# Second-layer biased attention: separate full-precision staging buffers for the x and mix turns, and a reordered 32-step schedule for x, qk, mix and stack events

A Trainium2 kernel in raw Bass, reviewed for correctness before it was run.

## The reference

~~~python
import numpy as np
import jax
import jax.numpy as jnp
def _softmax(x, axis=-1):
    return jax.nn.softmax(x, axis=axis)
def _gelu(x):
    return jax.nn.gelu(x, approximate=True)
def _silu(x):
    return jax.nn.silu(x)
def _sigmoid(x):
    return jax.nn.sigmoid(x)
def _layernorm(x, axis=-1, eps=1e-05):
    m = jnp.mean(x, axis=axis, keepdims=True)
    v = jnp.var(x, axis=axis, keepdims=True)
    return (x - m) / jnp.sqrt(v + eps)
def _scatter_add(tgt, idx, src, axis=0):
    return tgt.at[idx].add(src)
def _segment_sum(src, seg, n):
    return jax.ops.segment_sum(src, seg, n)
kernel_name = 'mk_prb_d2_jaxref_r4_18b752'
def setup_inputs(seed: int=0):
    np.random.seed(seed)
    _w = jnp.asarray
    def _L0_attn_setup():
        import jax, jax.numpy as jnp
        import numpy as np
        DIM = 256
        N_HEADS = 16
        HEAD_DIM = DIM // N_HEADS
        D_LATENT = 64
        B, T = (1, 1024)
        key = jax.random.key(seed)
        ks = jax.random.split(key, 6)
        s = 0.02
        return {'x': jax.random.normal(ks[0], (B, T, DIM), dtype=jnp.float32), 'W_DKV': jax.random.normal(ks[1], (DIM, D_LATENT), dtype=jnp.float32) * s, 'W_UK': jax.random.normal(ks[2], (D_LATENT, DIM), dtype=jnp.float32) * s, 'W_UV': jax.random.normal(ks[3], (D_LATENT, DIM), dtype=jnp.float32) * s, 'W_UQ': jax.random.normal(ks[4], (DIM, DIM), dtype=jnp.float32) * s, 'W_O': jax.random.normal(ks[5], (DIM, DIM), dtype=jnp.float32) * s}
    _L0_attn_in = _L0_attn_setup()
    def _L0_ffn_setup():
        import jax, jax.numpy as jnp
        import numpy as np
        D_IN, D_HID = (256, 1024)
        def _ternary(key, shape):
            return jax.random.randint(key, shape, -1, 2).astype(jnp.float32)
        def _tlin(x, w, s):
            return jnp.einsum('bsi,oi->bso', x, w) * s
        key = jax.random.key(seed)
        ks = jax.random.split(key, 12)
        inv = lambda fan: 1.0 / np.sqrt(fan).astype(np.float32)
        return {'x': jax.random.normal(ks[0], (4, 512, D_IN), dtype=jnp.float32), 'w1_w': _ternary(ks[1], (D_HID, D_IN)), 'w1_s': jax.random.uniform(ks[2], (D_HID,), dtype=jnp.float32) * inv(D_IN), 'w2_w': _ternary(ks[3], (D_HID, D_IN)), 'w2_s': jax.random.uniform(ks[4], (D_HID,), dtype=jnp.float32) * inv(D_IN), 'h1_w': _ternary(ks[5], (D_HID, D_HID)), 'h1_s': jax.random.uniform(ks[6], (D_HID,), dtype=jnp.float32) * inv(D_HID), 'h2_w': _ternary(ks[7], (D_HID, D_HID)), 'h2_s': jax.random.uniform(ks[8], (D_HID,), dtype=jnp.float32) * inv(D_HID), 'w3_w': _ternary(ks[9], (D_IN, D_HID)), 'w3_s': jax.random.uniform(ks[10], (D_IN,), dtype=jnp.float32) * inv(D_HID)}
    _L0_ffn_in = _L0_ffn_setup()
    def _L1_attn_setup():
        import jax, jax.numpy as jnp
        import numpy as np
        DIM = 256
        HEADS = 16
        HEAD_DIM = DIM // HEADS
        NUM_FILTERS = 4
        NUM_TAPS = 101
        RES = 128
        def _fir_fft(c, sig):
            R = sig.shape[0]
            L = R + c.shape[0] - 1
            out = jnp.fft.ifft(jnp.fft.fft(sig, n=L) * jnp.fft.fft(c, n=L)).real
            return out[:R]
        key = jax.random.key(seed)
        ks = jax.random.split(key, 5)
        B, S = (2, 512)
        x = jax.random.normal(ks[0], (B, S, DIM), dtype=jnp.float32)
        Wqkv = jax.random.normal(ks[1], (3 * DIM, DIM), dtype=jnp.float32) * DIM ** (-0.5)
        Wout = jax.random.normal(ks[2], (DIM, DIM), dtype=jnp.float32) * DIM ** (-0.5)
        Wpos = jax.random.normal(ks[3], (HEADS, NUM_FILTERS), dtype=jnp.float32) * 0.5
        coeffs = jax.random.normal(ks[4], (NUM_FILTERS, NUM_TAPS), dtype=jnp.float32) * 0.05
        return {'x': x, 'Wqkv': Wqkv, 'Wout': Wout, 'Wpos': Wpos, 'coeffs': coeffs}
    _L1_attn_in = _L1_attn_setup()
    def _L1_ffn_setup():
        import jax, jax.numpy as jnp
        import numpy as np
        DM, NE, ES, ESZ = (256, 16, 4, 64)
        BATCH, SEQ = (8, 512)
        key = jax.random.key(seed)
        k = jax.random.split(key, 5)
        scale = 0.02
        return {'x': jax.random.normal(k[0], (BATCH, SEQ, DM), dtype=jnp.float32), 'controller': jax.random.normal(k[1], (DM, NE, ES), dtype=jnp.float32) * scale, 'f1': jax.random.normal(k[2], (DM, NE, ES, ESZ), dtype=jnp.float32) * scale, 'f2': jax.random.normal(k[3], (NE, ES, ESZ, DM), dtype=jnp.float32) * scale, 'bias': jax.random.normal(k[4], (NE, ES, ESZ), dtype=jnp.float32) * scale}
    _L1_ffn_in = _L1_ffn_setup()
    _d = {'L0_attn_x': _L0_attn_in['x'], 'L0_attn_W_DKV': _L0_attn_in['W_DKV'], 'L0_attn_W_UK': _L0_attn_in['W_UK'], 'L0_attn_W_UV': _L0_attn_in['W_UV'], 'L0_attn_W_UQ': _L0_attn_in['W_UQ'], 'L0_attn_W_O': _L0_attn_in['W_O'], 'L0_ffn_w1_w': _L0_ffn_in['w1_w'], 'L0_ffn_w1_s': _L0_ffn_in['w1_s'], 'L0_ffn_w2_w': _L0_ffn_in['w2_w'], 'L0_ffn_w2_s': _L0_ffn_in['w2_s'], 'L0_ffn_h1_w': _L0_ffn_in['h1_w'], 'L0_ffn_h1_s': _L0_ffn_in['h1_s'], 'L0_ffn_h2_w': _L0_ffn_in['h2_w'], 'L0_ffn_h2_s': _L0_ffn_in['h2_s'], 'L0_ffn_w3_w': _L0_ffn_in['w3_w'], 'L0_ffn_w3_s': _L0_ffn_in['w3_s'], 'L1_attn_Wqkv': _L1_attn_in['Wqkv'], 'L1_attn_Wout': _L1_attn_in['Wout'], 'L1_attn_Wpos': _L1_attn_in['Wpos'], 'L1_attn_coeffs': _L1_attn_in['coeffs'], 'L1_ffn_controller': _L1_ffn_in['controller'], 'L1_ffn_f1': _L1_ffn_in['f1'], 'L1_ffn_f2': _L1_ffn_in['f2'], 'L1_ffn_bias': _L1_ffn_in['bias']}
    _x0 = _d['L0_attn_x']
    _d['L0_attn_x'] = jax.random.normal(jax.random.fold_in(jax.random.key(seed), 1), (8, 512, 256), dtype=_x0.dtype)
    del _x0
    return _d
def reference(L0_attn_x, L0_attn_W_DKV, L0_attn_W_UK, L0_attn_W_UV, L0_attn_W_UQ, L0_attn_W_O, L0_ffn_w1_w, L0_ffn_w1_s, L0_ffn_w2_w, L0_ffn_w2_s, L0_ffn_h1_w, L0_ffn_h1_s, L0_ffn_h2_w, L0_ffn_h2_s, L0_ffn_w3_w, L0_ffn_w3_s, L1_attn_Wqkv, L1_attn_Wout, L1_attn_Wpos, L1_attn_coeffs, L1_ffn_controller, L1_ffn_f1, L1_ffn_f2, L1_ffn_bias):
    def _L0_attn_ref(x, W_DKV, W_UK, W_UV, W_UQ, W_O):
        import jax, jax.numpy as jnp
        import numpy as np
        DIM = 256
        N_HEADS = 16
        HEAD_DIM = DIM // N_HEADS
        D_LATENT = 64
        B, T = (1, 1024)
        b, t, d = x.shape
        h, hd = (N_HEADS, HEAD_DIM)
        c_kv = x @ W_DKV
        k = (c_kv @ W_UK).reshape(b, t, h, hd)
        v = (c_kv @ W_UV).reshape(b, t, h, hd)
        q = (x @ W_UQ).reshape(b, t, h, hd)
        scale = 1.0 / jnp.sqrt(jnp.asarray(hd, x.dtype))
        scores = jnp.einsum('bqhd,bkhd->bhqk', q, k) * scale
        causal = jnp.tril(jnp.ones((t, t), dtype=bool))
        scores = jnp.where(causal, scores, jnp.asarray(-jnp.inf, scores.dtype))
        probs = jax.nn.softmax(scores, axis=-1)
        ctx = jnp.einsum('bhqk,bkhd->bqhd', probs, v).reshape(b, t, d)
        return ctx @ W_O
    def _L0_ffn_ref(x, w1_w, w1_s, w2_w, w2_s, h1_w, h1_s, h2_w, h2_s, w3_w, w3_s):
        import jax, jax.numpy as jnp
        import numpy as np
        D_IN, D_HID = (256, 1024)
        def _ternary(key, shape):
            return jax.random.randint(key, shape, -1, 2).astype(jnp.float32)
        def _tlin(x, w, s):
            return jnp.einsum('bsi,oi->bso', x, w) * s
        h = jax.nn.silu(_tlin(x, w1_w, w1_s)) * _tlin(x, w2_w, w2_s)
        h = jax.nn.gelu(_tlin(h, h1_w, h1_s), approximate=False)
        h = jax.nn.gelu(_tlin(h, h2_w, h2_s), approximate=False)
        return _tlin(h, w3_w, w3_s)
    def _L1_attn_ref(x, Wqkv, Wout, Wpos, coeffs):
        import jax, jax.numpy as jnp
        import numpy as np
        DIM = 256
        HEADS = 16
        HEAD_DIM = DIM // HEADS
        NUM_FILTERS = 4
        NUM_TAPS = 101
        RES = 128
        def _fir_fft(c, sig):
            R = sig.shape[0]
            L = R + c.shape[0] - 1
            out = jnp.fft.ifft(jnp.fft.fft(sig, n=L) * jnp.fft.fft(c, n=L)).real
            return out[:R]
        B, S, D = x.shape
        scale = HEAD_DIM ** (-0.5)
        proto = jnp.linspace(0.0, 1.0, RES).astype(x.dtype)
        table = jax.vmap(_fir_fft, in_axes=(0, None))(coeffs, proto).T
        r = jnp.arange(S)
        rel = jnp.abs(r[None, :] - r[:, None]).astype(jnp.float32) / max(S - 1, 1)
        idx = jnp.clip(jnp.round(rel * (RES - 1)).astype(jnp.int32), 0, RES - 1)
        pos_feat = table[idx]
        pos_bias = jnp.einsum('ijf,hf->hij', pos_feat, Wpos)
        qkv = jnp.einsum('bsd,ed->bse', x, Wqkv)
        q, k, v = jnp.split(qkv, 3, axis=-1)
        q = q.reshape(B, S, HEADS, HEAD_DIM)
        k = k.reshape(B, S, HEADS, HEAD_DIM)
        v = v.reshape(B, S, HEADS, HEAD_DIM)
        logits = jnp.einsum('bihd,bjhd->bhij', q, k) * scale + pos_bias[None]
        attn = jax.nn.softmax(logits, axis=-1)
        out = jnp.einsum('bhij,bjhd->bihd', attn, v).reshape(B, S, D)
        return jnp.einsum('bsd,ed->bse', out, Wout)
    def _L1_ffn_ref(x, controller, f1, f2, bias):
        import jax, jax.numpy as jnp
        import numpy as np
        DM, NE, ES, ESZ = (256, 16, 4, 64)
        BATCH, SEQ = (8, 512)
        ne = controller.shape[1]
        d = x.shape[-1]
        grouped = x.reshape(x.shape[:-2] + (-1, ne, d))
        logits = jnp.einsum('...btd,des->...btes', grouped, controller)
        tie = jnp.linspace(0.0, 1e-06, ne, dtype=logits.dtype).reshape(ne, 1, 1)
        logits = logits + tie
        perm = (logits == jnp.max(logits, axis=-3, keepdims=True)).astype(x.dtype)
        sel = jnp.einsum('...btd,...btes->...besd', grouped, perm)
        inner = jax.nn.relu(jnp.einsum('...besd,desf->...besf', sel, f1) + bias)
        inter = jnp.einsum('...besf,esfd->...besd', inner, f2)
        out = jnp.einsum('...besd,...btes->...btd', inter, perm)
        return out.reshape(x.shape)
    x = L0_attn_x
    xn = _layernorm(x, axis=-1)
    x = x + _L0_attn_ref(xn, L0_attn_W_DKV, L0_attn_W_UK, L0_attn_W_UV, L0_attn_W_UQ, L0_attn_W_O) + _L0_ffn_ref(xn, L0_ffn_w1_w, L0_ffn_w1_s, L0_ffn_w2_w, L0_ffn_w2_s, L0_ffn_h1_w, L0_ffn_h1_s, L0_ffn_h2_w, L0_ffn_h2_s, L0_ffn_w3_w, L0_ffn_w3_s)
    xn = _layernorm(x, axis=-1)
    x = x + _L1_attn_ref(xn, L1_attn_Wqkv, L1_attn_Wout, L1_attn_Wpos, L1_attn_coeffs) + _L1_ffn_ref(xn, L1_ffn_controller, L1_ffn_f1, L1_ffn_f2, L1_ffn_bias)
    return x
_drawn_inputs = setup_inputs
def setup_inputs(seed=0):
    import zlib
    import numpy as np
    out = dict(_drawn_inputs(seed))
    spreads = {}
    factors = {}
    for name, (base, spread) in spreads.items():
        noise = np.random.default_rng([zlib.crc32(name.encode()), seed]).standard_normal(out[name].shape)
        drawn = base * np.exp(spread * noise) if base else spread * noise
        out[name] = jnp.asarray(drawn.astype(out[name].dtype))
    for name, factor in factors.items():
        out[name] = (out[name] * factor).astype(out[name].dtype)
    return out
~~~

## The kernel before

This version failed with a data race:

~~~text
RaceCondition: Single-core race (core 0)
READ(l1_xl) without proper synchronization with prior op WRITE(l1_xl) which is Pool instruction #521, but this READ is only synchronized with Pool instructions through #520.
Prior Instruction I-6049 :  PL TensorTensor wait:S[l1_xh_ready]>=2 out=[dt.float32r@l1_xl_set:[[1024, 128], [1, 1024]]] in=[dt.float32@l1_full_set:[[1024, 128], [1, 1024]], dt.float32@l1_xh_set:[[1024, 128], [1, 1024]]] op=AluOpType.subtract  update:S[l1_xl_ready]++1
Current Instruction I-7830 :  PE Matmult wait:S[l1_a_max]>=15 out=[dt.float32@l1_slot1_set:[[1024, 128], [1, 256]]] in=[dt.float32r@l1_wv_set:[[1024, 128], [1, 256]], dt.float32r@l1_xl_set:[[1024, 128], [1, 128]]] start_tensor_calc=True stop_tensor_calc=False tile_size=(128, 128) tile_position=(0, 0) 
~~~

Parts that the change does not touch are left out, as marked.

~~~python
from contextlib import ExitStack
import numpy as np
import concourse.bass as bass
from concourse import mybir
F32 = mybir.dt.float32
F32R = mybir.dt.float32r
BF16 = mybir.dt.bfloat16
ALU = mybir.AluOpType
ACT = mybir.ActivationFunctionType
AX_X = mybir.AxisListType.X
P = 128
B, T, D = 8, 512, 256
KD = D // P
TT = T // P
H, HD = 16, 16
PAIRS = H // 2
QUADS = H // 4
HROWS = P // 2
LATENT = 64
HID = 1024
KH = HID // P
NE, ES, ESZ = 16, 4, 64
E = NE * ES
GROUPS = B * T // NE
RES, TAPS = 128, 101
NEG = -1.0e30
MIN_N = 256
PARTS = ((0, 1), (1, 0), (0, 0))
EPS = 1.0e-5
UW = 2 * T - P
# ... lines 31 to 35 left out
def consts():
# ... lines 37 to 51 left out
    tie = np.tile(np.float32(1e-6) * step, (P, T // NE)).astype(np.float32)
# ... lines 53 to 67 left out
def latent_attention(nc, x_d, out_d, xh_d, xl_d, w, c):
    with ExitStack() as ctx:
        def sb(name, shape, dt=F32):
            return ctx.enter_context(nc.sbuf_tensor(f"l0_{name}", shape, dt))
        tallies = []
        def sem(name, per=0, grant=0, unit=1):
            tallies.append(Tally(ctx.enter_context(nc.semaphore(f"l0_{name}")), per, grant, unit))
            return tallies[-1]
        STEPS, LAG, RING = 32, 13, 4
# ... lines 77 to 101 left out
        slots = [ctx.enter_context(nc.psum_tensor(f"l0_slot{j}", [P, 2, T], F32)) for j in range(3)]
        m_bank, o_bank = (ctx.enter_context(nc.psum_tensor(f"l0_{n}", [P, T], F32)) for n in ("m_bank", "o_bank"))
# ... lines 104 to 127 left out
        STEADY = []
        def later(s):
            return -(s // STEPS), s % STEPS
        placed = [[] for s in range(STEPS)]
# ... lines 132 to 164 left out
        LAST_READ = {"score": a_max, "prob": p_exp, "x_turn": xt_full, "v": v_ready, "qk": qk_copied,
                     "heads_turn": mix_ready, "mix_turn": mt_full, "out": out_ready}
        READS = {"heads_turn": 2}
        USES = [e for e in STEADY if e[0] in LAST_READ]
        assert len(USES) % 3 == 0
        def slot(kind, n):
            return slots[[(u[0], u[2]) for u in USES].index((kind, n)) % 3]
        def there(b):
            return not isinstance(b, int) or 0 <= b < B
        def turns(eng, emit):
# ... lines 175 to 201 left out
        with nc.Block() as block:
            @block.sync
            def _(sp):
                def emit(kind, b, n, i):
# ... lines 206 to 208 left out
                    if kind == "x_low":
                        wait(sp, xh_ready, 1, b)
                        sp.dma_start(xh_d[b], xh[:].bitcast(F32)).then_inc(x_saved.sem, 16)
                        wait(sp, xl_ready, 1, b)
                        sp.dma_start(xl_d[b], xl[:].bitcast(F32)).then_inc(x_saved.sem, 16)
                    if kind == "stack":
                        hold(sp, held_sp, low_ready, n // 2 + 1, b)
# ... lines 216 to 241 left out
            def _(pool):
                def emit(kind, b, n, i):
# ... lines 244 to 246 left out
                    if kind == "x_low":
                        wait(pool, xh_ready, 1, b)
                        pool.tensor_tensor(xl[:], x_full[:], xh[:].bitcast(F32), ALU.subtract).then_inc(xl_ready.sem, 1)
                    if kind == "qk_low":
                        wait(pool, high_ready, n + 1, b)
                        pool.tensor_tensor(parts[:, n, 0:4:3], qk_full[:], parts[:, n, 1:3].bitcast(F32),
                                           ALU.subtract).then_inc(low_ready.sem, 1)
                    if kind == "mix_low":
                        wait(pool, mh_ready, 1, b)
                        pool.tensor_tensor(mixt[:, 1], mix_full[:], mixt[:, 0].bitcast(F32), ALU.subtract)\
                            .then_inc(ml_ready.sem, 1)
                    if kind == "prob":
                        g, j, pr, wide, q0 = prob_of(n)
# ... lines 260 to 268 left out
            def _(act):
# ... lines 270 to 272 left out
                act.wait_ge(consts_in.sem, 16 * 5)
                act.copy(half_b[:], half[:]).then_inc(half_ready.sem, 1)
                act.wait_ge(w_in["c"].sem, 16)
                for twice in range(2):
# ... lines 277 to 284 left out
                def emit(kind, b, n, i):
                    if kind == "x_copy":
                        wait(act, xt_ps, 1, b)
                        wait(act, xl_ready, 1, b - 1)
                        act.copy(x_full[:], slot("x_turn", 0)[:]).then_inc(xt_full.sem, 1)
                    if kind == "latent_top":
                        wait(act, c_ps, 1, b)
                        act.copy(top[:], m_bank[:]).then_inc(c_top.sem, 1)
                    if kind == "qk_copy":
                        wait(act, qk_ps, n + 1, b)
                        wait(act, low_ready, n, b)
                        act.copy(qk_full[:], slot("qk", n)[:]).then_inc(qk_copied.sem, 1)
                    if kind == "v":
                        wait(act, v_ps, 1, b)
# ... lines 299 to 301 left out
                    if kind == "prob":
# ... lines 303 to 306 left out
                        act.activation(prob[:, n // 2 % RING, 2 * pr:2 * pr + 2, j * P:T],
                                       slot(kind, n)[:, :, j * P - q0:wide], ACT.Exp).then_inc(p_exp.sem, 1)
                    if kind == "heads_copy":
                        wait(act, value_ps, TT * n + TT, b)
                        wait(act, ot_ps, n // 2, b)
                        act.copy(o_sb[:, n % 2], o_bank[:]).then_inc(o_copied.sem, 1)
                    if kind == "mix_copy":
                        wait(act, mt_ps, 1, b)
                        wait(act, ml_ready, 1, b - 1)
                        act.copy(mix_full[:], slot("mix_turn", 0)[:]).then_inc(mt_full.sem, 1)
                    if kind == "out":
                        wait(act, out_saved, 1, b - 1)
# ... lines 319 to 327 left out
            def _(dve):
                def emit(kind, b, n, i):
# ... lines 330 to 339 left out
                    if kind == "ln":
                        wait(dve, rstd_ready, 1, b)
                        dve.tensor_scalar(xn[:, n], x_in[:, n], moments[:, n, 0:1], rstd[:, n:n + 1],
                                          ALU.subtract, ALU.mult).then_inc(xn_ready.sem, 1)
                    if kind == "x_high":
                        wait(dve, x_saved, 2, b - 1)
                        wait(dve, xt_full, 1, b)
                        dve.tensor_copy(xh[:], x_full[:]).then_inc(xh_ready.sem, 1)
                    if kind == "latent_low":
                        wait(dve, c_top, 1, b)
                        dve.scalar_tensor_tensor(cs[:], top[:].bitcast(F32), c_low, m_bank[:],
                                                 ALU.mult, ALU.add).then_inc(c_ready.sem, 1)
                    if kind == "qk_high":
                        for g in (2 * n, 2 * n + 1):
                            wait(dve, stack_in[g], 6, b - 1)
                        wait(dve, qk_copied, n + 1, b)
                        dve.tensor_copy(parts[:, n, 1:3], qk_full[:]).then_inc(high_ready.sem, 1)
                    if kind == "mix_high":
                        wait(dve, mt_full, 1, b)
                        dve.tensor_copy(mixt[:, 0], mix_full[:]).then_inc(mh_ready.sem, 1)
                    if kind == "score":
                        g, pr, t, wide = score_of(n)
# ... lines 362 to 384 left out
                for twice in range(2):
                    cut = slice(twice * LATENT, (twice + 1) * LATENT)
                    dve.tensor_tensor(wc[:, 1, :, cut], raw["c"][:, :, 0:LATENT], wc[:, 0, :, cut].bitcast(F32),
                                      ALU.subtract).then_inc(w_ready.sem, 1)
                dve.wait_ge(w_high.sem, 3)
                dve.tensor_tensor(wq[:, 1], raw["q"][:], wq[:, 0].bitcast(F32), ALU.subtract).then_inc(w_ready.sem, 1)
                dve.wait_ge(w_high.sem, 4)
                dve.scalar_tensor_tensor(wk[:, 1], raw["k"][:, 0], HD ** -0.5, wk[:, 0].bitcast(F32),
                                         ALU.mult, ALU.subtract).then_inc(w_ready.sem, 1)
                dve.wait_ge(w_high.sem, 5)
                dve.tensor_tensor(wv[:, 1], raw["v"][:, 0], wv[:, 0].bitcast(F32), ALU.subtract).then_inc(w_ready.sem, 1)
                dve.wait_ge(w_high.sem, 6)
                dve.tensor_tensor(wo[:, 1], raw_wo[:], wo[:, 0].bitcast(F32), ALU.subtract).then_inc(w_ready.sem, 1)
                turns(dve, emit)
            @block.tensor
            def _(pe):
# ... lines 401 to 414 left out
                def emit(kind, b, n, i):
# ... lines 416 to 422 left out
                    if kind == "latent":
                        wait(pe, tops_ready, 1, b - 1)
                        wait(pe, xl_ready, 1, b)
                        product(m_bank[:], [(wc[:, p, k], (xl if q else xh)[:, k]) for k in range(KD)
                                            for p, q in PARTS]).then_inc(c_ps.sem, 1)
# ... lines 428 to 502 left out
                    if kind == "out":
                        out = claim(kind, n, i)
                        wait(pe, ml_ready, 1, b)
                        for t in range(TT):
                            ins = product(out[:, t // 2, (t % 2) * D:(t % 2 + 1) * D],
# ... lines 508 to 516 left out
def biased_attention(nc, x_d, out_d, xh_d, xl_d, xn_d, w, c):
    with ExitStack() as ctx:
        def sb(name, shape, dt=F32):
            return ctx.enter_context(nc.sbuf_tensor(f"l1_{name}", shape, dt))
        tallies = []
        def sem(name, per=0, grant=0, unit=1):
            tallies.append(Tally(ctx.enter_context(nc.semaphore(f"l1_{name}")), per, grant, unit))
            return tallies[-1]
        STEPS, LAG, RING, TAKEN = 32, 12, 4, 3
        ident, power = sb("ident", [P, P]), sb("power", [P, TT])
        bias = sb("bias", [P, H, UW])
        names = ("q", "k", "v")
        wq, wk, wv, wo = (sb(f"w{n}", [P, 2, KD, D], F32R) for n in ("q", "k", "v", "o"))
        x_in, xn = sb("x_in", [P, TT, D]), sb("xn", [P, TT, D])
        stats, moments = sb("stats", [P, TT, 6]), sb("moments", [P, TT, 2])
        var_eps, rstd = sb("var_eps", [P, TT]), sb("rstd", [P, TT])
        xh, xl = sb("xh", [P, KD, T], F32R), sb("xl", [P, KD, T], F32R)
        full, qk_full = sb("full", [P, 2, T]), sb("qk_full", [P, 2, T])
        parts = sb("parts", [P, 2, 4, T], F32R)
        stacks = sb("stacks", [P, 2, PAIRS, T], F32R)
        peak, tops = sb("peak", [P, QUADS, 2, 2, TT]), sb("tops", [NE, QUADS, P], F32R)
        vals_sb = sb("vals", [P, TT * H * (HD + 1) + 32])
        vals = vals_sb[:, 0:TT * H * (HD + 1)].rearrange("p (n d) -> p n d", n=TT * H)
        prob = sb("prob", [P, RING, 4, T])
        minus = prob[0:2, 2:4].rearrange("r u a t -> r (u a) t")
        raw = {n: prob[:, 0, m].rearrange("p (k d) -> p k d", k=KD) for m, n in enumerate(names + ("o",))}
        o_sb = sb("o_sb", [P, 2, T])
        inv = sb("inv", [P, QUADS, TT, 4])
        mix, mixt = sb("mix", [P, TT, D]), sb("mixt", [P, 2, KD, T], F32R)
        out_sb = sb("out_sb", [P, TT, D])
        slots = [ctx.enter_context(nc.psum_tensor(f"l1_slot{j}", [P, 2, T], F32)) for j in range(3)]
        m_bank, o_bank = (ctx.enter_context(nc.psum_tensor(f"l1_{n}", [P, T], F32)) for n in ("m_bank", "o_bank"))
# ... lines 549 to 574 left out
        STEADY = []
        def later(s):
            return -(s // STEPS), s % STEPS
        placed = [[] for s in range(STEPS)]
        for g in range(QUADS):
            for j in range(TT):
                off, s = later(8 * g + 2 * j + 3 + TAKEN + LAG)
                placed[s].append(("value", off, TT * g + j))
                if j == TT - 1:
                    placed[s].append(("heads_copy", off, g))
                    if g % 2:
                        off, s = later(8 * g + 10 + TAKEN + LAG)
                        placed[s].append(("heads_turn", off, g // 2))
                        placed[s].append(("heads_norm", off, g // 2))
        for s, events in {0: [("x_load", 1, 0)],
                          16: [("v", 0, 0)],
                          18: [("mix_turn", -1, 0), ("mix_copy", -1, 0), ("mix_high", -1, 0), ("mix_low", -1, 0)],
                          24: [("out", -1, 0)], 25: [("store", -1, 0)],
                          3: [("ln_stats", 1, 0)], 4: [("ln_stats", 1, 1)], 5: [("ln_stats", 1, 2)],
                          6: [("ln_stats", 1, 3), ("ln_rstd", 1, 0)],
                          8: [("ln", 1, 0)], 9: [("ln", 1, 1)], 10: [("ln", 1, 2)], 11: [("ln", 1, 3)],
                          12: [("x_turn", 1, 0), ("x_copy", 1, 0), ("x_high", 1, 0), ("x_low", 1, 0)],
                          17: [("qk", 1, 0), ("qk_copy", 1, 0), ("qk_high", 1, 0), ("qk_low", 1, 0)],
                          21: [("qk", 1, 1), ("qk_copy", 1, 1), ("qk_high", 1, 1), ("qk_low", 1, 1)]}.items():
            placed[s] += events
        for g in range(QUADS):
            off, s = later(8 * g + 9)
            placed[s].append(("maxima", off, g))
            off, s = later(8 * g + 8 + LAG - STEPS)
            placed[s].append(("stack", off, g))
        for s in range(STEPS):
            STEADY += placed[s]
            STEADY.append(("prob", 0 if s >= LAG else -1, (s - LAG) % STEPS))
            at = s - LAG - TAKEN
            STEADY.append(("prob_exp", 0 if at >= 0 else -1, at % STEPS))
            STEADY.append(("score", 0, s))
        LAST_READ = {"score": a_max, "prob": None, "x_turn": xt_full, "v": v_ready, "qk": qk_copied,
                     "heads_turn": mix_ready, "mix_turn": mt_full, "out": out_ready}
        READS = {"heads_turn": 2}
        USES = [e for e in STEADY if e[0] in LAST_READ]
        assert len(USES) % 3 == 0
# ... lines 616 to 619 left out
        def released(kind, k):
            if kind == "prob":
                return (p_copied, added(k)[1]) if pooled(k) else added(k)
            return LAST_READ[kind], READS.get(kind, 1) * (k + 1)
        def slot(kind, n):
            return slots[[(u[0], u[2]) for u in USES].index((kind, n)) % 3]
        def there(b):
            return not isinstance(b, int) or 0 <= b < B
        def turns(eng, emit):
# ... lines 629 to 658 left out
        with nc.Block() as block:
            @block.sync
            def _(sp):
                def emit(kind, b, n, i):
# ... lines 663 to 665 left out
                    if kind == "x_low":
                        wait(sp, xn_ready, TT, b)
                        sp.dma_start(xn_d[b], xn[:]).then_inc(xn_saved.sem, 16)
                        wait(sp, xh_ready, 1, b)
                        sp.dma_start(xh_d[b], xh[:].bitcast(F32)).then_inc(x_saved.sem, 16)
                        wait(sp, xl_ready, 1, b)
                        sp.dma_start(xl_d[b], xl[:].bitcast(F32)).then_inc(x_saved.sem, 16)
                    if kind == "stack":
                        hold(sp, held_sp, low_ready, n // 2 + 1, b)
# ... lines 675 to 696 left out
                sp.dma_start(stacks[HROWS - 1:P:HROWS, 1].bitcast(F32), minus).then_inc(keyed.sem, 16)
                turns(sp, emit)
                sp.wait_ge(x_saved.sem, x_saved.at(2, B - 1))
                sp.wait_ge(xn_saved.sem, xn_saved.at(1, B - 1))
            @block.gpsimd
            def _(pool):
                def emit(kind, b, n, i):
                    if kind == "ln_rstd":
                        wait(pool, eps_done, 1, b)
                        nc.gpsimd.tensor_tensor(rstd[:], var_eps[:], power[:], ALU.pow).then_inc(rstd_ready.sem, 1)
                    if kind == "x_low":
                        wait(pool, xh_ready, 1, b)
                        pool.tensor_tensor(xl[:], full[:], xh[:].bitcast(F32), ALU.subtract).then_inc(xl_ready.sem, 1)
                    if kind == "qk_low":
                        wait(pool, high_ready, n + 1, b)
                        pool.tensor_tensor(parts[:, n, 0:4:3], qk_full[:], parts[:, n, 1:3].bitcast(F32),
                                           ALU.subtract).then_inc(low_ready.sem, 1)
                    if kind == "mix_low":
                        wait(pool, mh_ready, 1, b)
                        pool.tensor_tensor(mixt[:, 1], full[:], mixt[:, 0].bitcast(F32), ALU.subtract)\
                            .then_inc(ml_ready.sem, 1)
                    if kind == "prob" and pooled(n):
                        wait(pool, p_copied, added(n)[1], b)
                        add_bias(pool, n, probs(n)).then_inc(p_pooled.sem, 1)
                pool.memset(minus, -1.0).then_inc(blank.sem, 1)
                pool.memset(stacks[:].bitcast(F32), 0.0).then_inc(blank.sem, 1)
                pool.wait_ge(consts_in.sem, 16 * 3)
                for g in range(QUADS):
                    pool.wait_ge(bias_in[g].sem, 16 * 4)
                turns(pool, emit)
            @block.scalar
            def _(act):
                act.sem_inc(out_saved.sem, 16)
                for h in range(H):
                    rising = bass.AP(w["ext"].tensor, w["ext"].offset + h * 2 * T, [[1, P], [1, UW]])
                    act.dma_start(bias[:, h], rising).then_inc(bias_in[h // 4].sem, 16)
                for name, dst in (("q", wq), ("k", wk), ("v", wv)):
                    act.wait_ge(w_in[name].sem, 16)
                    act.activation(dst[:, 0], raw[name], ACT.Copy, scale=HD ** -0.5 if name == "k" else 1.0)\
                       .then_inc(w_high.sem, 1)
                act.wait_ge(consts_in.sem, 16 * 3)
                act.copy(wo[:, 0], raw["o"]).then_inc(w_high.sem, 1)
                def emit(kind, b, n, i):
                    if kind == "x_copy":
                        wait(act, xt_ps, 1, b)
                        wait(act, ml_ready, 1, b - 3)
                        act.copy(full[:], slot("x_turn", 0)[:]).then_inc(xt_full.sem, 1)
                    if kind == "qk_copy":
                        wait(act, qk_ps, n + 1, b)
                        wait(act, low_ready, n, b)
                        act.copy(qk_full[:], slot("qk", n)[:]).then_inc(qk_copied.sem, 1)
                    if kind == "v":
                        wait(act, v_ps, 1, b)
                        wait(act, value_ps, QUADS * TT, b - 1)
                        act.copy(vals[:, :, 0:HD], slot(kind, 0)[:].rearrange("p a (n d) -> p (a n) d", d=HD))\
                           .then_inc(v_ready.sem, 1)
                    if kind == "prob":
                        if n % 2 == 0:
                            wait(act, value_ps, n // 2 + 1 - RING, b)
                        if pooled(n):
                            wait(act, b_ps, n + 1, b)
                            act.copy(probs(n), slot(kind, n)[:]).then_inc(p_copied.sem, 1)
                    if kind == "prob_exp":
                        wait(act, *added(n), b)
                        act.activation(probs(n), probs(n), ACT.Exp).then_inc(p_exp.sem, 1)
                    if kind == "heads_copy":
                        wait(act, value_ps, TT * n + TT, b)
                        wait(act, ot_ps, n // 2, b)
                        act.copy(o_sb[:, n % 2], o_bank[:, ::-1]).then_inc(o_copied.sem, 1)
                    if kind == "mix_copy":
                        wait(act, mt_ps, 1, b)
                        if there(b + 2):
                            wait(act, xl_ready, 1, b + 2)
                        act.copy(full[:], slot("mix_turn", 0)[:]).then_inc(mt_full.sem, 1)
                    if kind == "out":
                        wait(act, out_saved, 1, b - 1)
                        wait(act, out_ps, 1, b)
                        act.copy(out_sb[:].rearrange("p (a t) d -> p a (t d)", a=2), slot(kind, 0)[:])\
                           .then_inc(out_ready.sem, 1)
                    if kind == "store":
                        wait(act, out_ready, 1, b)
                        act.dma_start(out_d[b].rearrange("(t p) d -> p t d", p=P), out_sb[:]).then_inc(out_saved.sem, 16)
                turns(act, emit)
                act.wait_ge(out_saved.sem, out_saved.at(1, B - 1))
            @block.vector
            def _(dve):
                def emit(kind, b, n, i):
# ... lines 784 to 790 left out
                            dve.bn_aggr(moments[:, t], stats[:, t]).then_inc(moments_done.sem, 1)
                        wait(dve, moments_done, TT, b)
                        dve.tensor_scalar(var_eps[:], moments[:, :, 1], EPS, None, ALU.add).then_inc(eps_done.sem, 1)
                    if kind == "ln":
                        wait(dve, rstd_ready, 1, b)
                        if n == 0:
                            wait(dve, xn_saved, 1, b - 1)
                        dve.tensor_scalar(xn[:, n], x_in[:, n], moments[:, n, 0:1], rstd[:, n:n + 1],
                                          ALU.subtract, ALU.mult).then_inc(xn_ready.sem, 1)
                    if kind == "x_high":
                        wait(dve, x_saved, 2, b - 1)
                        wait(dve, xt_full, 1, b)
                        dve.tensor_copy(xh[:], full[:]).then_inc(xh_ready.sem, 1)
                    if kind == "qk_high":
                        for g in (2 * n, 2 * n + 1):
                            wait(dve, stack_in[g], 6, b - 1)
                        wait(dve, qk_copied, n + 1, b)
                        dve.tensor_copy(parts[:, n, 1:3], qk_full[:]).then_inc(high_ready.sem, 1)
                    if kind == "mix_high":
                        wait(dve, mt_full, 1, b)
                        dve.tensor_copy(mixt[:, 0], full[:]).then_inc(mh_ready.sem, 1)
                    if kind == "score":
                        g, pr, t = score_of(n)
                        if n % 8 == 0 and isinstance(b, int) and b == 0:
                            dve.wait_ge(bias_in[g].sem, 16 * 4)
                        hold(dve, held_dve, a_ps, n + 1, b)
                        for a in range(2):
                            src = slot(kind, n)[:, a]
                            ins = dve.tensor_tensor_reduce(src, src, bias[:, 4 * g + 2 * pr + a, t * P:t * P + T], 1.0,
                                                           3 * NEG, ALU.add, ALU.max, peak[:, g, a, pr, t:t + 1])
                        ins.then_inc(a_max.sem, 1)
                    if kind == "prob" and not pooled(n):
                        wait(dve, value_ps, n // 2 + 1 - RING, b)
                        wait(dve, b_ps, n + 1, b)
                        add_bias(dve, n, slot(kind, n)[:]).then_inc(p_added.sem, 1)
                    if kind == "maxima":
                        wait(dve, m_ps, n + 1, b)
# ... lines 828 to 844 left out
                for m, (name, dst) in enumerate((("q", wq), ("k", wk), ("v", wv), ("o", wo))):
                    dve.wait_ge(w_high.sem, m + 1)
                    dve.scalar_tensor_tensor(dst[:, 1], raw[name], HD ** -0.5 if name == "k" else 1.0,
                                             dst[:, 0].bitcast(F32), ALU.mult, ALU.subtract).then_inc(w_ready.sem, 1)
                turns(dve, emit)
            @block.tensor
            def _(pe):
# ... lines 852 to 865 left out
                def emit(kind, b, n, i):
# ... lines 867 to 873 left out
                    if kind == "qk":
                        out = claim(kind, n, i)
                        cut = slice(n * P, (n + 1) * P)
                        wait(pe, xl_ready, 1, b)
                        for m, weight in enumerate((wq, wk)):
                            ins = product(out[:, m], [(weight[:, p, k, cut], (xl if q else xh)[:, k]) for k in range(KD)
# ... lines 880 to 941 left out
                    if kind == "out":
                        out = claim(kind, n, i)
                        wait(pe, ml_ready, 1, b)
                        for t in range(TT):
                            ins = product(out[:, t // 2, (t % 2) * D:(t % 2 + 1) * D],
# ... lines 947 to 959 left out
class BiasTable:
    def __init__(self, nc, ctx, wpos, coeffs, ext_d, c, banks):
        def sb(name, shape):
            return ctx.enter_context(nc.sbuf_tensor(f"t_{name}", shape, F32))
        def sem(name):
            return ctx.enter_context(nc.semaphore(f"t_{name}"))
# ... lines 966 to 989 left out
def ffn(nc, x_d, attn_d, xh_d, xl_d, out_d, w, c, lo_d, bias):
    with ExitStack() as ctx:
        def sb(name, shape, dt=F32):
            return ctx.enter_context(nc.sbuf_tensor(f"f_{name}", shape, dt))
        tallies = []
        def sem(name, per=0, grant=0, unit=1):
            tallies.append(Tally(ctx.enter_context(nc.semaphore(f"f_{name}")), per, grant, unit))
# ... lines 997 to 1006 left out
        psum = [ctx.enter_context(nc.psum_tensor(f"f_ps{j}", [P, T], F32)) for j in range(8)]
        CH, RING = 1024, 4
# ... lines 1009 to 1015 left out
        with nc.sbuf_tensor("f_raw", [P, RING, CH], F32) as raw, nc.sbuf_tensor("f_junk", [P, 2, CH], F32) as junk, \
             nc.sbuf_tensor("f_peaks", [P, 2, len(chunks)], F32) as peaks, \
             nc.sbuf_tensor("f_peak", [P, 1], F32) as peak, nc.sbuf_tensor("f_any", [1, 1], F32) as top, \
# ... lines 1019 to 1043 left out
            def _(dve):
# ... lines 1045 to 1053 left out
                dve.wait_ge(compared.sem, len(chunks))
                dve.tensor_reduce(peak[:], peaks[:].rearrange("p a n -> p (a n)"), AX_X, ALU.max).then_inc(peak_done.sem, 1)
                dve.wait_ge(peak_ps.sem, 1)
                dve.tensor_reduce(top[:], psum[0][0:1, 0:P], AX_X, ALU.max).then_inc(peak_done.sem, 1)
                dve.wait_ge(peak_done.sem, 2)
                dve.tensor_scalar(flag[:], top[:], 0.0, None, ALU.is_gt)
# ... lines 1060 to 1070 left out
        with nc.sbuf_tensor("f_raw2", [P, 2, CH], F32) as raw, nc.sbuf_tensor("f_lo", [P, 2, CH], F32) as lo, \
# ... lines 1072 to 1081 left out
            def _(dve):
                with dve.If(dve.value_load(flag[0:1, 0:1], min_val=0, max_val=1) == 1):
                    for n, (m, k) in enumerate(chunks):
# ... lines 1085 to 1087 left out
                        dve.tensor_tensor(lo[:, n % 2, 0:wide[m]], raw[:, n % 2, 0:wide[m]], hi[m][:, k].bitcast(F32),
                                          ALU.subtract).then_inc(lo_done.sem, 1)
            @block.scalar
            def _(act):
# ... lines 1092 to 1116 left out
        STREAM = [(m, o) for o in range(KH) for m in ("w1", "w2")] + [("h1", o) for o in range(KH)] + \
                 [("h2", o) for o in range(KH)] + [("w3", 0)]
        with nc.Block() as block:
            @block.sync
            def _(sp):
                any_low = sp.value_load(flag[0:1, 0:1], min_val=0, max_val=1)
                def load(b):
                    sp.dma_start(xh[:].bitcast(F32), xh_d[b]).then_inc(xt_in.sem, 16)
                    sp.dma_start(xl[:].bitcast(F32), xl_d[b]).then_inc(xt_in.sem, 16)
                def load_sums(b):
                    sp.dma_start(x_in[:], x_d[b].rearrange("(t p) d -> p t d", p=P)).then_inc(x_in_s.sem, 16)
                    sp.dma_start(attn[:], attn_d[b].rearrange("(t p) d -> p t d", p=P)).then_inc(x_in_s.sem, 16)
                def batch(b):
                    load_sums(b)
                    with sp.If(any_low == 1):
                        for n, (m, o) in enumerate(STREAM):
                            sp.wait_ge(lo_used.sem, lo_used.at(n if m == "w3" else max(n - 1, 0), b))
                            src = lo_d[m].rearrange("(k p) n -> p k n", p=P)
                            if m == "w3":
# ... lines 1136 to 1152 left out
            def _(pool):
                with pool.Fori(0, B) as i:
                    for n in range(3 * KH):
# ... lines 1156 to 1160 left out
                        pool.tensor_tensor(hl[layer % 2][:, o], full[:, n % 2], hh[layer % 2][:, o].bitcast(F32),
                                           ALU.subtract).then_inc(h_lo.sem, 1)
            @block.scalar
            def _(act):
                with act.Fori(0, B) as i:
                    for o in range(KH):
# ... lines 1167 to 1171 left out
                        if o:
                            act.wait_ge(gate_done.sem, gate_done.at(o, i))
                            act.activation(hh[0][:, o - 1], full[:, (o - 1) % 2], ACT.Copy).then_inc(h_hi.sem, 1)
                    act.wait_ge(gate_done.sem, gate_done.at(KH, i))
                    act.activation(hh[0][:, KH - 1], full[:, (KH - 1) % 2], ACT.Copy).then_inc(h_hi.sem, 1)
                    for n in range(KH, 3 * KH):
                        layer, o = n // KH, n % KH
                        act.wait_ge(h_ps.sem, h_ps.at(n - KH + 1, i))
                        act.wait_ge(h_lo.sem, h_lo.at(n - 1, i))
                        act.activation(full[:, n % 2], hidden[(n - KH) % 4][:], ACT.Gelu,
                                       scale=(h1_s if layer == 1 else h2_s)[:, o:o + 1]).then_inc(h_full.sem, 1)
            @block.vector
            def _(dve):
                dve.sem_inc(lo_used.sem, 1)
                dve.sem_inc(out_saved.sem, 16)
                with dve.Fori(0, B) as i:
                    for n in range(3 * KH):
# ... lines 1189 to 1198 left out
                        else:
                            dve.wait_ge(h_full.sem, h_full.at(n - KH + 1, i))
                            dve.tensor_copy(hh[layer % 2][:, o], full[:, n % 2]).then_inc(h_hi.sem, 1)
                    dve.wait_ge(out_saved.sem, out_saved.at(0, i))
                    for m in range(2):
# ... lines 1204 to 1321 left out
def select(nc, sel, xh_d, xl_d, xn_d, pt_d, controller, c):
    with ExitStack() as ctx:
        def sb(name, shape, dt=F32):
            return ctx.enter_context(nc.sbuf_tensor(f"s_{name}", shape, dt))
        tallies = []
        def sem(name, per=0, grant=0, unit=1):
            tallies.append(Tally(ctx.enter_context(nc.semaphore(f"s_{name}")), per, grant, unit))
            return tallies[-1]
        G = P // NE
# ... lines 1331 to 1339 left out
        banks = [ctx.enter_context(nc.psum_tensor(f"s_ps{j}", [P, T], F32)) for j in range(8)]
# ... lines 1341 to 1363 left out
        with nc.Block() as block:
            @block.sync
            def _(sp):
                def front(b, s):
                    wait(sp, lg_ps, -1, b)
                    sp.dma_start(xh[:, s].bitcast(F32), xh_d[b]).then_inc(xt_in[s].sem, 16)
                    sp.dma_start(xl[:, s].bitcast(F32), xl_d[b]).then_inc(xt_in[s].sem, 16)
                    wait(sp, tl_ready, -1, b)
                    sp.dma_start(xn[:, s], xn_d[b]).then_inc(xn_in[s].sem, 16)
                skewed(sp, front, nothing, nothing)
            @block.gpsimd
            def _(pool):
                def front(b, s):
                    slot_wait(pool, xn_in[s], 1, b, s)
                    wait(pool, th_ready, 1, b)
                    wait(pool, sel_ps, 2 * TT, b - 2)
                    pool.tensor_tensor(tl[:, s], xn[:, s], th[:, s].bitcast(F32), ALU.subtract).then_inc(tl_ready.sem, 1)
                def back(b, s, after):
                    wait(pool, perm_ready, 1, b)
# ... lines 1383 to 1479 left out
def experts(nc, sel, inter_d, f1, f2, bias, c):
    with ExitStack() as ctx:
        def sb(name, shape, dt=F32):
            return ctx.enter_context(nc.sbuf_tensor(f"e_{name}", shape, dt))
        tallies = []
        def sem(name, per=0, grant=0, unit=1):
            tallies.append(Tally(ctx.enter_context(nc.semaphore(f"e_{name}")), per, grant, unit))
# ... lines 1487 to 1489 left out
        R, GH, TURNS = 2, GROUPS // P, E // 4
# ... lines 1491 to 1494 left out
        banks = [ctx.enter_context(nc.psum_tensor(f"e_ps{j}", [P, T], F32)) for j in range(8)]
# ... lines 1496 to 1605 left out
def combine(nc, inter_d, pt_d, x_d, attn_d, out_d):
    with ExitStack() as ctx:
        def sb(name, shape, dt=F32):
            return ctx.enter_context(nc.sbuf_tensor(f"c_{name}", shape, dt))
        tallies = []
        def sem(name, per=0, grant=0, unit=1):
            tallies.append(Tally(ctx.enter_context(nc.semaphore(f"c_{name}")), per, grant, unit))
            return tallies[-1]
        C = 4
# ... lines 1615 to 1617 left out
        banks = [ctx.enter_context(nc.psum_tensor(f"c_ps{j}", [P, T], F32)) for j in range(TT)]
# ... lines 1619 to 1685 left out
_INS = ["L0_attn_x", "L0_attn_W_DKV", "L0_attn_W_UK", "L0_attn_W_UV", "L0_attn_W_UQ", "L0_attn_W_O",
# ... lines 1687 to 1689 left out
_TRANSPOSED = {"L0_ffn_w1_w", "L0_ffn_w2_w", "L0_ffn_h1_w", "L0_ffn_h2_w", "L0_ffn_w3_w", "L1_attn_Wqkv",
               "L1_attn_Wout", "L1_attn_Wpos", "L1_ffn_bias"}
_FLAT = {"L1_ffn_controller": (D, E), "L1_ffn_f1": (D, E * ESZ), "L1_ffn_f2": (E * ESZ, D), "L1_ffn_bias": (E, ESZ)}
_BY_TILE = {"L0_ffn_w1_s", "L0_ffn_w2_s", "L0_ffn_h1_s", "L0_ffn_h2_s"}
def program(nc, a, out, c):
    def scratch(name, shape, dt=F32):
        return nc.dram_tensor(name, shape, dt, kind=SCRATCH).ap()
# ... lines 1697 to 1718 left out
    with nc.sbuf_tensor("sel", [P, KD, E, GROUPS], F32) as sel:
# ... lines 1720 to 1722 left out
SCRATCH = "Internal"
def kernel(**inputs):
# ... lines 1725 to 1736 left out
    for name, x in arrays.items():
        ap = nc.dram_tensor(name, x.shape, mybir.dt.from_np(x.dtype), kind="ExternalInput").ap()
        (cs if name.startswith("c_") else aps)[name.removeprefix("in_")] = ap
    out = nc.dram_tensor("out", (B, T, D), F32, kind="ExternalOutput").ap()
# ... lines 1741 to 1744 left out
~~~

## The change

The pipeline must not overwrite `xh` and `xl` with the next batch before the current batch's `v` product has read them. The x events of batch b+1 therefore move to step 17, behind `v` at step 16, and the qk, mix and stack 0 events move later to match. The shared `full` buffer becomes `x_full` and `mix_full`, so each copy waits only for its own previous low part, as the first-layer attention already does.

~~~diff
--- before.py
+++ after.py
@@ -530,9 +530,9 @@
         x_in, xn = sb("x_in", [P, TT, D]), sb("xn", [P, TT, D])
         stats, moments = sb("stats", [P, TT, 6]), sb("moments", [P, TT, 2])
         var_eps, rstd = sb("var_eps", [P, TT]), sb("rstd", [P, TT])
         xh, xl = sb("xh", [P, KD, T], F32R), sb("xl", [P, KD, T], F32R)
-        full, qk_full = sb("full", [P, 2, T]), sb("qk_full", [P, 2, T])
+        x_full, qk_full, mix_full = (sb(f"{n}_full", [P, 2, T]) for n in ("x", "qk", "mix"))
         parts = sb("parts", [P, 2, 4, T], F32R)
         stacks = sb("stacks", [P, 2, PAIRS, T], F32R)
         peak, tops = sb("peak", [P, QUADS, 2, 2, TT]), sb("tops", [NE, QUADS, P], F32R)
         vals_sb = sb("vals", [P, TT * H * (HD + 1) + 32])
@@ -587,21 +587,21 @@
                         placed[s].append(("heads_turn", off, g // 2))
                         placed[s].append(("heads_norm", off, g // 2))
         for s, events in {0: [("x_load", 1, 0)],
                           16: [("v", 0, 0)],
-                          18: [("mix_turn", -1, 0), ("mix_copy", -1, 0), ("mix_high", -1, 0), ("mix_low", -1, 0)],
+                          19: [("mix_turn", -1, 0), ("mix_copy", -1, 0), ("mix_high", -1, 0), ("mix_low", -1, 0)],
                           24: [("out", -1, 0)], 25: [("store", -1, 0)],
                           3: [("ln_stats", 1, 0)], 4: [("ln_stats", 1, 1)], 5: [("ln_stats", 1, 2)],
                           6: [("ln_stats", 1, 3), ("ln_rstd", 1, 0)],
                           8: [("ln", 1, 0)], 9: [("ln", 1, 1)], 10: [("ln", 1, 2)], 11: [("ln", 1, 3)],
-                          12: [("x_turn", 1, 0), ("x_copy", 1, 0), ("x_high", 1, 0), ("x_low", 1, 0)],
-                          17: [("qk", 1, 0), ("qk_copy", 1, 0), ("qk_high", 1, 0), ("qk_low", 1, 0)],
-                          21: [("qk", 1, 1), ("qk_copy", 1, 1), ("qk_high", 1, 1), ("qk_low", 1, 1)]}.items():
+                          17: [("x_turn", 1, 0), ("x_copy", 1, 0), ("x_high", 1, 0), ("x_low", 1, 0)],
+                          22: [("qk", 1, 0), ("qk_copy", 1, 0), ("qk_high", 1, 0), ("qk_low", 1, 0)],
+                          25: [("qk", 1, 1), ("qk_copy", 1, 1), ("qk_high", 1, 1), ("qk_low", 1, 1)]}.items():
             placed[s] += events
         for g in range(QUADS):
             off, s = later(8 * g + 9)
             placed[s].append(("maxima", off, g))
-            off, s = later(8 * g + 8 + LAG - STEPS)
+            off, s = later(max(8 * g + 8 + LAG, 26) - STEPS if g else 27 - STEPS)
             placed[s].append(("stack", off, g))
         for s in range(STEPS):
             STEADY += placed[s]
             STEADY.append(("prob", 0 if s >= LAG else -1, (s - LAG) % STEPS))
@@ -705,16 +705,16 @@
                         wait(pool, eps_done, 1, b)
                         nc.gpsimd.tensor_tensor(rstd[:], var_eps[:], power[:], ALU.pow).then_inc(rstd_ready.sem, 1)
                     if kind == "x_low":
                         wait(pool, xh_ready, 1, b)
-                        pool.tensor_tensor(xl[:], full[:], xh[:].bitcast(F32), ALU.subtract).then_inc(xl_ready.sem, 1)
+                        pool.tensor_tensor(xl[:], x_full[:], xh[:].bitcast(F32), ALU.subtract).then_inc(xl_ready.sem, 1)
                     if kind == "qk_low":
                         wait(pool, high_ready, n + 1, b)
                         pool.tensor_tensor(parts[:, n, 0:4:3], qk_full[:], parts[:, n, 1:3].bitcast(F32),
                                            ALU.subtract).then_inc(low_ready.sem, 1)
                     if kind == "mix_low":
                         wait(pool, mh_ready, 1, b)
-                        pool.tensor_tensor(mixt[:, 1], full[:], mixt[:, 0].bitcast(F32), ALU.subtract)\
+                        pool.tensor_tensor(mixt[:, 1], mix_full[:], mixt[:, 0].bitcast(F32), ALU.subtract)\
                             .then_inc(ml_ready.sem, 1)
                     if kind == "prob" and pooled(n):
                         wait(pool, p_copied, added(n)[1], b)
                         add_bias(pool, n, probs(n)).then_inc(p_pooled.sem, 1)
@@ -738,10 +738,10 @@
                 act.copy(wo[:, 0], raw["o"]).then_inc(w_high.sem, 1)
                 def emit(kind, b, n, i):
                     if kind == "x_copy":
                         wait(act, xt_ps, 1, b)
-                        wait(act, ml_ready, 1, b - 3)
-                        act.copy(full[:], slot("x_turn", 0)[:]).then_inc(xt_full.sem, 1)
+                        wait(act, xl_ready, 1, b - 1)
+                        act.copy(x_full[:], slot("x_turn", 0)[:]).then_inc(xt_full.sem, 1)
                     if kind == "qk_copy":
                         wait(act, qk_ps, n + 1, b)
                         wait(act, low_ready, n, b)
                         act.copy(qk_full[:], slot("qk", n)[:]).then_inc(qk_copied.sem, 1)
@@ -764,11 +764,10 @@
                         wait(act, ot_ps, n // 2, b)
                         act.copy(o_sb[:, n % 2], o_bank[:, ::-1]).then_inc(o_copied.sem, 1)
                     if kind == "mix_copy":
                         wait(act, mt_ps, 1, b)
-                        if there(b + 2):
-                            wait(act, xl_ready, 1, b + 2)
-                        act.copy(full[:], slot("mix_turn", 0)[:]).then_inc(mt_full.sem, 1)
+                        wait(act, ml_ready, 1, b - 1)
+                        act.copy(mix_full[:], slot("mix_turn", 0)[:]).then_inc(mt_full.sem, 1)
                     if kind == "out":
                         wait(act, out_saved, 1, b - 1)
                         wait(act, out_ps, 1, b)
                         act.copy(out_sb[:].rearrange("p (a t) d -> p a (t d)", a=2), slot(kind, 0)[:])\
@@ -799,17 +798,17 @@
                                           ALU.subtract, ALU.mult).then_inc(xn_ready.sem, 1)
                     if kind == "x_high":
                         wait(dve, x_saved, 2, b - 1)
                         wait(dve, xt_full, 1, b)
-                        dve.tensor_copy(xh[:], full[:]).then_inc(xh_ready.sem, 1)
+                        dve.tensor_copy(xh[:], x_full[:]).then_inc(xh_ready.sem, 1)
                     if kind == "qk_high":
                         for g in (2 * n, 2 * n + 1):
                             wait(dve, stack_in[g], 6, b - 1)
                         wait(dve, qk_copied, n + 1, b)
                         dve.tensor_copy(parts[:, n, 1:3], qk_full[:]).then_inc(high_ready.sem, 1)
                     if kind == "mix_high":
                         wait(dve, mt_full, 1, b)
-                        dve.tensor_copy(mixt[:, 0], full[:]).then_inc(mh_ready.sem, 1)
+                        dve.tensor_copy(mixt[:, 0], mix_full[:]).then_inc(mh_ready.sem, 1)
                     if kind == "score":
                         g, pr, t = score_of(n)
                         if n % 8 == 0 and isinstance(b, int) and b == 0:
                             dve.wait_ge(bias_in[g].sem, 16 * 4)
~~~

## The check

The check is the build for the chip, then a run in the instruction-level simulator with its race detector on. The run must end, and the outputs must be finite and agree with the reference within bounds. The ways it can end:

A. it passes
B. a data race: two accesses to the same memory (SBUF, PSUM or DRAM) that nothing orders, a PSUM bank conflict among them
C. a semaphore race: a wait that different increments can meet, or an increment or clear that is not ordered with a wait and can change what the wait sees
D. deadlock or hang: instructions wait on each other for ever, whether the build finds the cycle, the simulator stops, or the run times out
E. NaN or inf turns up in an output or on the way
F. wrong values: finite, but they differ from the reference by more than the check allows
G. a read of memory that was never written or still holds another tile's data, or an access out of bounds
H. the build refuses the kernel: no space, an operand or instruction that the hardware rules do not allow, or a check of the builder such as low-precision accumulation
I. the chip stops the program with an error

## The review, before the run

**The reported race.** `v` of batch b runs at step 16, and `x_turn` of b+1 now runs at step 17. TensorE issues the `v` matmuls before the transposes, and the skill's TensorE page says matmuls complete in program order. `xt_ps` therefore implies that `v` has read `xh` and `xl`. The chain runs on through `x_copy` (`xt_full`), `x_high` (`xh_ready`) and `x_low`. This race is closed.

**`xh`/`xl` against their DMAs.** `x_high` keeps `wait(dve, x_saved, 2, b - 1)`, and `x_low` follows through `xh_ready`. Safe.

**`x_full`.** `x_copy` waits `xl_ready` of b-1. That Pool subtract followed `xh_ready`, so both readers are done. Safe.

**`mix_full`, `mixt`.** `mix_copy` waits `ml_ready` of b-1. `mix_high` reaches `mixt` only after `mix_turn`, which TensorE issues after the previous `out`. Safe.

**`xn`.** `ln` of the next batch is at steps 8 to 11. On the Vector queue it follows the earlier `x_high`, which waited on `xt_full`. Safe.

**Stacks and parts.** The new offsets put stack 0 at step 27, stack 1 at 28 (both offset 1), stack 2 at 4 and stack 3 at 12 (both offset 0). qk 0 at 22 precedes stack 0, and qk 1 at 25 precedes the next trip's stack 2. `qk_high` waits on stacks of the previous batch that are earlier in the schedule. The visible waits point backwards.

**PSUM slots.** The uses are 32 scores, 32 probs and 8 others, 72 in all, so the ring of three still divides. At step 17 `score` takes the slot of `heads_turn`, whose reader `heads_norm` comes earlier in the same step.

**Space.** The listed tensors total 212,528 bytes per partition with the third 4 KiB buffer. The skill's SBUF page leaves about 208 KiB. That fits by about 300 bytes before padding, provided the hidden lines allocate nothing more. It is tight, so some build risk remains.

**Schedule dictionary, the least trusted place.** The literal already contains `24: [("out", -1, 0)], 25: [("store", -1, 0)],`. The last changed line adds `25: [("qk", 1, 1), ("qk_copy", 1, 1), ("qk_high", 1, 1), ("qk_low", 1, 1)]}`. In a Python dict literal the second value for a key silently replaces the first. `placed[25]` receives the qk events, and `("store", -1, 0)` never enters `STEADY`. Before the change qk 1 had key 21, so there was no clash. The assertion on `USES` cannot notice, because `store` is not in `LAST_READ`.

`emit` for `store` holds the only visible `dma_start(out_d[b]...)` and the only visible increment of `out_saved` besides `act.sem_inc(out_saved.sem, 16)`. The counts on ScalarE are then:

- `out` of batch 0 runs in iteration 1 and waits `out_saved, 1, b - 1` with b-1 = -1. The initial 16 covers it.
- `out` of batch 1 runs in iteration 2, step 24. It needs the save of batch 0, a count of 32. The semaphore stays at 16.

ScalarE stops there. It no longer copies pooled probabilities or runs `prob_exp`, so TensorE blocks on slot releases and values, and the other engines follow. Even without that wait, the closing `act.wait_ge(out_saved.sem, out_saved.at(1, B - 1))` could never be met. Missing output or unwritten reads in `combine` would show only after this block, which is never left.

**Numerics.** The split into high and low parts is unchanged.

A: 2%, B: 5%, C: 1%, D: 84%, E: 0.5%, F: 1%, G: 1.5%, H: 4.5%, I: 0.5%

Forecast: D

## The result

The version deadlocked.

~~~text
DeadlockException: Deadlock detected!
simulate(): machine quiescent with 7 timeline(s) still parked — deadlock:
  core 0 I-5962: parked on SemWait { wait: SyncWait { sync_type: semaphore, id: 242, ant_name: Some("l1_tops_ready"), wait_mode: sem_ge_reg, wait_value: None, wait_reg: Some("SP_tmp_5959") }, receive_overhead_ns: 0 }
  core 0 I-6186: parked on SemWait { wait: SyncWait { sync_type: semaphore, id: 245, ant_name: Some("l1_p_copied"), wait_mode: sem_ge_reg, wait_value: None, wait_reg: Some("Pool_tmp_6183") }, receive_overhead_ns: 35 }
  core 0 I-6188: parked on DeviceAcquire { device: Engine { engine: Pool, component: WAIT_STAGE }, role: OTHER, parts: DeviceParts { mask: 65535, mode: 0 } }
  core 0 I-6674: parked on SemWait { wait: SyncWait { sync_type: semaphore, id: 157, ant_name: Some("l1_out_saved"), wait_mode: sem_ge_reg, wait_value: None, wait_reg: Some("Activation_tmp_6671") }, receive_overhead_ns: 4 }
  core 0 I-7479: parked on SemWait { wait: SyncWait { sync_type: semaphore, id: 228, ant_name: Some("l1_qk_copied"), wait_mode: sem_ge_reg, wait_value: None, wait_reg: Some("DVE_tmp_7476") }, receive_overhead_ns: 7 }
  core 0 I-7481: parked on DeviceAcquire { device: Engine { engine: DVE, component: WAIT_STAGE }, role: OTHER, parts: DeviceParts { mask: 65535, mode: 0 } }
  core 0 I-8526: parked on SemWait { wait: SyncWait { sync_type: semaphore, id: 158, ant_name: Some("l1_out_ready"), wait_mode: sem_ge_reg, wait_value: None, wait_reg: Some("PE_PE_turns_fori_8018_i_snap_8021") }, receive_overhead_ns: 12 }
  The program has branches, so an instruction said to be still to come may never run.
  Core 0: ACT is stuck at I-6674 (EventSemaphore, just before kernel.py:773): l1_out_saved (Sem157) is 16 and must be >= 32. Everything found on this core that adds to it has run; ACT I-6285 (EventSemaphore, just before kernel.py:732) is the last in program order.
  Core 0: DVE is stuck at I-7479 (TensorCopy, kernel.py:807): l1_qk_copied (Sem228) is 7 and must be >= 8. ACT I-6640 (TensorCopy, kernel.py:747) adds 1 on each pass of its loop, and ACT is stuck in that loop at I-6674; 1 more instruction would add to it.
  Core 0: PE is stuck at I-8526 (EventSemaphore, just before kernel.py:863): l1_out_ready (Sem158) is 1 and must be >= 2. ACT I-6675 (TensorCopy, kernel.py:773) adds 1 on each pass of its loop, and ACT is stuck in that loop at I-6674; 2 more instructions would add to it.
[cut]
~~~

## The repair

A later version passed the same check. Against the failing version:

~~~diff
--- before.py
+++ after.py
@@ -589,19 +589,19 @@
         for s, events in {0: [("x_load", 1, 0)],
                           16: [("v", 0, 0)],
                           19: [("mix_turn", -1, 0), ("mix_copy", -1, 0), ("mix_high", -1, 0), ("mix_low", -1, 0)],
                           24: [("out", -1, 0)], 25: [("store", -1, 0)],
                           3: [("ln_stats", 1, 0)], 4: [("ln_stats", 1, 1)], 5: [("ln_stats", 1, 2)],
                           6: [("ln_stats", 1, 3), ("ln_rstd", 1, 0)],
                           8: [("ln", 1, 0)], 9: [("ln", 1, 1)], 10: [("ln", 1, 2)], 11: [("ln", 1, 3)],
                           17: [("x_turn", 1, 0), ("x_copy", 1, 0), ("x_high", 1, 0), ("x_low", 1, 0)],
                           22: [("qk", 1, 0), ("qk_copy", 1, 0), ("qk_high", 1, 0), ("qk_low", 1, 0)],
-                          25: [("qk", 1, 1), ("qk_copy", 1, 1), ("qk_high", 1, 1), ("qk_low", 1, 1)]}.items():
+                          26: [("qk", 1, 1), ("qk_copy", 1, 1), ("qk_high", 1, 1), ("qk_low", 1, 1)]}.items():
             placed[s] += events
         for g in range(QUADS):
             off, s = later(8 * g + 9)
             placed[s].append(("maxima", off, g))
             off, s = later(max(8 * g + 8 + LAG, 26) - STEPS if g else 27 - STEPS)
             placed[s].append(("stack", off, g))
         for s in range(STEPS):
             STEADY += placed[s]
             STEADY.append(("prob", 0 if s >= LAG else -1, (s - LAG) % STEPS))
~~~

## Why

**The fault.** The event dictionary already holds `24: [("out", -1, 0)], 25: [("store", -1, 0)],`. The change ends the same literal with `25: [("qk", 1, 1), ("qk_copy", 1, 1), ("qk_high", 1, 1), ("qk_low", 1, 1)]}`. A Python dict literal keeps only the last value for a repeated key, so `("store", -1, 0)` never reaches `placed` or `STEADY`. No engine emits `store`, and its `act.dma_start(out_d[b]...)` with `.then_inc(out_saved.sem, 16)` is never built. Before the change this qk group had key 21, so there was no clash.

**The arithmetic.** `act.sem_inc(out_saved.sem, 16)` gives `out_saved` its only increment. The event `out` waits with `wait(act, out_saved, 1, b - 1)`. For batch 0 the initial 16 is enough. For batch 1 the save of batch 0 must be counted as well, which makes 32. The tool reports exactly this at I-6674: `l1_out_saved (Sem157) is 16 and must be >= 32`. It adds `Everything found on this core that adds to it has run`. ScalarE therefore waits for an increment that does not exist. VectorE, TensorE and Pool wait on ScalarE.

**The engines behind it.**

- VectorE: `qk_high` waits `qk_copied` at `n + 1`, two per batch, so 8 means batch 3, n = 1. That is step 25 of the iteration whose `out` is batch 1, since qk has offset 1 and `out` has offset -1. On ScalarE the `out` of step 24 comes before the `qk_copy` of step 25. ScalarE stops at the first, so the count stays at 7 and VectorE waits.
- TensorE: it needs `out_ready` at 2. That is `READS.get(kind, 1) * (k + 1)` for batch 1. On ScalarE the wait I-6674 precedes the copy I-6675 that would add it. The line at which TensorE waits is left out; a slot claim fits the count.
- Pool is parked on `l1_p_copied`, which in the printed code only the ScalarE copy of pooled probabilities raises.
- SP is parked on `l1_tops_ready`. Its producer is in lines left out and the message is cut, so that link is not shown.

**The repair.** It changes one key, 25 to 26. All keys are then distinct, `store` is placed at step 25 again, and each batch adds 16 to `out_saved`. This cures the fault: the missing DMA and its increment exist again, and no wait was loosened. Moving the qk group one step later is only the means. Step 26 lies before the next trip's stacks 2 and 3, which need qk 1. Putting `store` and the qk group into one list under key 25 would also bring the event back (not run).

**What has nothing to do with it.** The split of `full` into `x_full` and `mix_full`, the new waits in `x_copy` and `mix_copy`, the move of `x_turn` behind `v`, and the stack offsets are all unchanged in the passing version. The first race is gone in that passing run with those lines in place. The runs do not show which of them were needed for that.

## On a chip

It would do harm on a chip: the increment is missing from the program, so ScalarE would wait for ever and the run would end in a timeout. The Trainium skill page "Debugging Trainium Hangs" names unsatisfiable semaphore waits as a cause of kernel hangs, and the missing increment follows from the code. No chip run is shown.

## The review in hindsight

The review named the cause and the right letter. The deciding step was reading the changed key 25 against the unchanged line `24: [("out", -1, 0)], 25: [("store", -1, 0)],` in the same literal, and then asking what `store` alone provides. It counted `out_saved` trip by trip and arrived at "It needs the save of batch 0, a count of 32. The semaphore stays at 16." The tool printed the same two numbers.

It also explained why the kernel's own assertion is blind: `store` is not in `LAST_READ`, so `len(USES) % 3 == 0` still holds. Its worry about space did not come true: the program reached the simulator, and the passing version has the same tensors.

## What to carry to other kernels

When a schedule is a dict literal and events move between steps, compare every new key with all the others in the literal, the unchanged lines included, because a repeated key drops the earlier events without an error. Then check that each event kind that an engine's `emit` handles still appears in the generated list, for instance with an assertion. For each semaphore, find the increment that meets the second trip's wait: an initial grant lets the first trip pass even when the real increment is gone.
